# A change to a kernel

A Trainium2 kernel in Tile. Each change is traced through the code before it is run; then its result is given, and at the end why.

## The kernel

This version passes the check below. Parts that the changes do not touch are left out, as marked.

~~~python
from contextlib import ExitStack
import concourse.bass as bass
import concourse.tile as tile
from concourse import mybir
from concourse.masks import make_identity
from concourse._compat import with_exitstack
F32 = mybir.dt.float32
AF = mybir.ActivationFunctionType
ALU = mybir.AluOpType
AX = mybir.AxisListType
PSUM = bass.MemoryType.PSUM
EPS = 1e-6
# ... lines 13 to 36 left out
):
    nc = tc.nc
    B, N, H = x.shape
    S = context.shape[1]
    MLP = w_mlp1.shape[1]
    P = 128
    NH = 16
    HD = H // NH
    KC = H // P
    NF = MLP // P
    HG = P // HD
    TP = 112
    TC = N // TP
    CP = 125
    CC = S // CP
    CH = CC // 2
    PB = 2
    NP = B // PB
# ... lines 55 to 60 stand in the diff
    small = ctx.enter_context(tc.tile_pool(name="small", bufs=4))
    dram = ctx.enter_context(tc.tile_pool(name="dram", bufs=1, space=bass.MemoryType.DRAM))
    ident = const.tile([P, P], F32, name="ident")
    make_identity(nc, ident)
    eps = const.tile([P, 1], F32, name="eps")
    nc.gpsimd.memset(eps, EPS)
    neghalf = const.tile([P, 4], F32, name="neghalf")
    nc.gpsimd.memset(neghalf, -0.5)
    ones = const.tile([P, P], F32, name="ones")
    nc.gpsimd.memset(ones, 1.0)
    nms = []
    for i in range(3):
        t = const.tile([TP, TC, HG, HD], F32, name=f"nm{i}")
        nc.gpsimd.memset(t, 0.0)
        nms.append(t)
    o_mod, o_qkv = 0, 6 * KC
    o_qc = o_qkv + 3 * KC
    o_kvc = o_qc + KC
    o_mlp = o_kvc + 2 * KC
    nbias = o_mlp + NF
    brow = const.tile([nbias, P], F32, name="brow")
    for off, vec in ((o_mod, b_mod), (o_qkv, b_qkv), (o_qc, b_qc), (o_kvc, b_kvc), (o_mlp, b_mlp1)):
        rows = vec.shape[0] // P
        nc.scalar.dma_start(out=brow[off : off + rows, :], in_=vec.rearrange("(r p) -> r p", p=P))
    bcol = const.tile([P, nbias], F32, name="bcol")
    def bias_rows(pool, vec, rows, name):
        t = pool.tile([rows, vec.shape[0]], F32, name=name, bufs=1)
# ... lines 88 to 106 stand in the diff
        return tc.keep_in_program_order(nc.tensor.matmul(*args, **kw))
    def turn(*args):
        return tc.keep_in_program_order(nc.tensor.transpose(*args))
    class Norm:
        def __init__(self, outs, ins, rows):
            self.outs, self.ins, self.rows = outs, ins, rows
            self.mv = small.tile([P, 4, 2], F32, name="mv", bufs=6)
        def stats(self, i):
            r = self.rows
            st = small.tile([P, 6], F32, name="stats")
            nc.vector.bn_stats(st[:r], self.ins[i])
            nc.vector.bn_aggr(self.mv[:r, i, :], st[:r])
        def apply(self):
            r, n = self.rows, len(self.ins)
            rstd = small.tile([P, 4], F32, name="rstd")
            nb = small.tile([P, 4], F32, name="nb")
            nc.gpsimd.tensor_tensor(rstd[:r, :n], self.mv[:r, :n, 1], eps[:r].to_broadcast([r, n]), ALU.add)
            nc.gpsimd.tensor_tensor(rstd[:r, :n], rstd[:r, :n], neghalf[:r, :n], ALU.pow)
            for i in range(n):
                nc.gpsimd.tensor_scalar(
                    nb[:r, i : i + 1], self.mv[:r, i, 0:1], rstd[:r, i : i + 1], -1.0, ALU.mult, ALU.mult
                )
                nc.gpsimd.tensor_scalar(
                    self.outs[i], self.ins[i], rstd[:r, i : i + 1], nb[:r, i : i + 1], ALU.mult, ALU.add
                )
        def all(self):
# ... lines 133 to 215 stand in the diff
            ALU.mult, ALU.add,
        )
    def transpose_pair(pool, psum, xn, p, i_shift, i_scale, k):
        ps = psum.tile([P, 512], F32, name="mm")
        for t in range(PT):
            turn(ps[:, t * TP : (t + 1) * TP], xn[t // TC][:, t % TC, k * P : (k + 1) * P], ident[:TP, :TP])
        xt = pool.tile([P, PN], F32, name="xt", bufs=2 * KC)
        for j in range(PB):
            modulate(ps[:, j * N : (j + 1) * N], xt[:, j * N : (j + 1) * N], PB * p + j, k, i_shift, i_scale)
        return xt
    def max_rows(pool, psum, nm):
        ps = psum.tile([P, 512], F32, name="mm")
        for c in range(TC):
            turn(ps[:, c * TP : (c + 1) * TP], nm[:, c].rearrange("p s d -> p (s d)"), ident[:TP, :TP])
        row = pool.tile([P, N], F32, name="mrow", bufs=2)
        nc.vector.tensor_copy(row, ps[:, :N])
        return row
    def weights_t(pool, psum, row, q_ap, k_ap, chunks, rows, bufs):
        st = psum.tile([P, HG, 512], F32, name="sc")
# ... lines 235 to 242 left out
        for j, kc in enumerate(chunks):
# ... lines 244 to 248 left out
        pt = pool.tile([rows, HG, n * N], F32, name="pt", bufs=bufs)
        nc.scalar.activation(pt, st[:rows, :, : n * N], AF.Exp)
        return pt
    def values(o, pt, v_ap, chunks, rows, first, last):
        for j, kc in enumerate(chunks):
            for what in range(2):
                for s in range(HG):
                    lhs = v_ap(s, kc) if what == 0 else ones[:rows, :HD]
                    mm(
                        o[s * HD : (s + 1) * HD, what * N : (what + 1) * N], lhs,
                        pt[:, s, j * N : (j + 1) * N],
# ... lines 260 to 262 left out
    def normalize(pool, o, dst):
        rinv = pool.tile([P, N], F32, name="rinv", bufs=1)
        nc.vector.reciprocal(rinv, o[:, N : 2 * N])
        nc.vector.tensor_tensor(dst, o[:, :N], rinv, ALU.mult)
    def value_bias(pool, psum, w, vec, o_v, name):
        t = bias_rows(pool, vec, TP, name)
        ps = psum.tile([P, 512], F32, name="mm")
        for g in range(KC):
            rep = small.tile([P, TP], F32, name="rep", bufs=2)
            nc.vector.tensor_copy(rep, bcol[:, o_v + g : o_v + g + 1].to_broadcast([P, TP]))
            mm(ps[:TP, :H], rep, w[:, g, :], start=(g == 0), stop=(g == KC - 1))
        nc.vector.tensor_tensor(t, ps[:TP, :H], t, ALU.add)
        return t
# ... lines 276 to 292 stand in the diff
        xts = {}
        xns = {}
        norms = {}
        gate = {}
        def project_qk(p, m):
# ... lines 298 to 304 stand in the diff
            bm = bcol[:, o_qkv + m : o_qkv + m + 1]
            if m < KC:
                nc.vector.tensor_scalar(t, ps[:, :PN], bm, SCALE, ALU.add, ALU.mult)
            else:
                nc.scalar.activation(t, ps[:, :PN], AF.Identity, bias=bm)
            qk[p, m] = t
        def project_v(p, c):
# ... lines 312 to 318 stand in the diff
            nc.scalar.copy(t, ps[:TP, :H])
            vs[p, c] = t
        def fetch(p):
            for b in range(PB * p, PB * (p + 1)):
                xs[b] = load_x(sa, tokens(x, b), 6)
        def norm_begin(p):
            for b in range(PB * p, PB * (p + 1)):
                xns[b] = sa.tile([TP, TC, H], F32, name="xn", bufs=PB)
                norms[b] = Norm(
                    [xns[b][:, c, :] for c in range(TC)], [xs[b][:, c, :] for c in range(TC)], TP
                )
        def turn_x(p, k):
            xts.setdefault(p, []).append(
                transpose_pair(
                    sa, ps_mm, [xns[PB * p + j] for j in range(PB)], p, i_shift_a, i_scale_a, k
                )
            )
# ... lines 336 to 343 stand in the diff
        def at_slot(p, u, slot, f):
            if p < NP:
                plan.setdefault((p, u, slot), []).append(f)
# ... lines 347 to 356 stand in the diff
                    at_slot(p, 0, 0, lambda n=n: fetch(n))
                at_slot(p, 1, 0, lambda n=n: norm_begin(n))
                for t in range(PT):
                    at_slot(
                        p, 1 + t // 2, t % 2, lambda n=n, t=t: norms[PB * n + t // TC].stats(t % TC)
                    )
                for j in range(PB):
                    at_slot(p, 1 + j, 1, lambda n=n, j=j: norms[PB * n + j].apply())
                for k in range(KC):
                    at_slot(p, 4 + k // 3, 1 - k // 3, lambda n=n, k=k: turn_x(n, k))
                for t in range(PT):
                    at_slot(p, 5 + t // 2, t % 2, lambda n=n, t=t: project_v(n, t))
                at_slot(p, 7, 0, lambda n=n: project_qk(n, 0))
                at_slot(p, 7, 1, lambda n=n: project_qk(n, KC))
        def self_scores(p, g, j, nm):
            sc = ps_s.tile([P, HG, 512], F32, name="sc")
            for c in range(TC):
                for s in range(HG):
                    r = slice(s * HD, (s + 1) * HD)
                    lo = j * N + c * TP
# ... lines 377 to 380 left out
            nc.vector.tensor_reduce(
                nm[:, :, :, 0].rearrange("p c s -> p s c"),
                sc[:TP, :, : TC * N].rearrange("p s (c t) -> p s c t", c=TC),
                AX.X, ALU.max, negate=True,
            )
        def self_weights(p, g, j, row):
            return weights_t(
                sa, ps_s, row,
                lambda s: qk[p, g][s * HD : (s + 1) * HD, j * N : (j + 1) * N],
                lambda s, kc: qk[p, KC + g][
                    s * HD : (s + 1) * HD, j * N + kc * TP : j * N + (kc + 1) * TP
                ],
                range(TC), TP, 2,
            )
        def self_values(p, g, j, pt):
            o = ps_o.tile([P, 512], F32, name="o")
            values(
                o, pt, lambda s, kc: vs[p, j * TC + kc][:, (g * HG + s) * HD : (g * HG + s + 1) * HD],
                range(TC), TP, True, True,
            )
# ... lines 401 to 412 stand in the diff
        project_qk(0, KC)
        for t in range(PT):
            project_v(0, t)
        bproj = value_bias(sa, ps_mm, wproj, b_proj, o_qkv + 2 * KC, "bproj")
        units = [(p, g, j) for p in range(NP) for g in range(KC) for j in range(PB)]
        was = None
        for i, (p, g, j) in enumerate(units):
            u = g * PB + j
            nm = nms[i % 3]
            self_scores(p, g, j, nm)
            run(plan, (p, u, 0))
            if was:
                pt = self_weights(*was, row)
            row = max_rows(sa, ps_mm, nm)
            run(plan, (p, u, 1))
# ... lines 428 to 447 stand in the diff
        kt = {}
# ... lines 449 to 464 stand in the diff
            lo = (c % CH) * CP
# ... lines 466 to 495 stand in the diff
            xns[b] = ca.tile([TP, TC, H], F32, name="xn", bufs=1)
            norms[b] = Norm(
                [xns[b][:, c, :] for c in range(TC)], [xs[b][:, c, :] for c in range(TC)], TP
            )
        def turn_x(b, k):
            if k == 0:
                xt[b] = ca.tile([P, KC, N], F32, name="xt", bufs=2)
            ps = ps_mm.tile([P, 512], F32, name="mm")
            for i in range(2):
                for c in range(TC):
                    lo = i * N + c * TP
                    turn(ps[:, lo : lo + TP], xns[b][:, c, (k + i) * P : (k + i + 1) * P], ident[:TP, :TP])
            nc.scalar.copy(xt[b][:, k : k + 2, :], ps[:, : 2 * N].rearrange("p (k t) -> p k t", k=2))
        def project_q(b, m):
            ps = ps_mm.tile([P, 512], F32, name="mm")
            for k in range(KC):
                mm(
                    ps[:, :N], wqc[:, k, m * P : (m + 1) * P], xt[b][:, k, :],
                    start=(k == 0), stop=(k == KC - 1),
                )
# ... lines 516 to 580 stand in the diff
            def __init__(self, b, g, row):
                self.u, self.row, self.pts = (b, g), row, {}
            def weights(self, n):
                self.pts[n] = cross_weights_t(*self.u, n, self.row)
            def values(self, n):
                if n == 0:
                    self.o = ps_o.tile([P, 512], F32, name="o")
                cross_values(*self.u, n, self.o, self.pts.pop(n))
                if n == CH - 1:
                    b, g = self.u
# ... lines 591 to 616 stand in the diff
        late = None
        for i, (b, g) in enumerate(units):
            part = small.tile([TP, TC, HG, 2], F32, name="part")
            cross_max(b, g, 0, 0, part)
            run(plan, (b, g, 0))
            if late:
                late.weights(0)
# ... lines 624 to 626 left out
            if late:
                late.weights(1)
                late.values(0)
            cross_max(b, g, 1, 0, part)
            run(plan, (b, g, 3))
            if late:
                late.weights(2)
                late.values(1)
            cross_max(b, g, 1, 1, part)
# ... lines 636 to 712 stand in the diff
    "L0_xcond_W_proj", "L0_xcond_b_proj", "L0_xcond_W_qc", "L0_xcond_b_qc",
    "L0_xcond_W_kvc", "L0_xcond_b_kvc", "L0_xcond_W_cproj", "L0_xcond_b_cproj",
    "L0_xcond_W_mlp1", "L0_xcond_b_mlp1", "L0_xcond_W_mlp2", "L0_xcond_b_mlp2",
]
_OUTS = [((16, 224, 512), "float32")]
def kernel(**inputs):
# ... lines 719 to 725 left out
    for name in _INS:
        a = _np.ascontiguousarray(inputs[name])
        arrays[f"in_{name}_dram"] = a
        args.append(nc.dram_tensor(f"in_{name}_dram", a.shape, _mybir.dt.from_np(a.dtype), kind="ExternalInput").ap())
    for i, (shape, dtype) in enumerate(_OUTS):
        dt = _mybir.dt.from_np(_np.dtype(dtype))
        args.append(nc.dram_tensor(f"out_{i}_dram", shape, dt, kind="ExternalOutput").ap())
# ... lines 733 to 737 left out
~~~

## The check

Each version is built for the chip and then run in the instruction-level simulator with its race detector on. The run must end, and the outputs must be finite and agree with the reference within bounds. A version can fail by a data race, a semaphore race, a deadlock, NaN or inf, wrong values, a read of memory that it has not written, or a refusal by the build. The simulator fills memory that was never written with NaN and refuses most reads of bytes that still belong to an earlier tile. Tile gives a tile its slot at its first write; tiles of one tag take their slots in the order in which the code first writes them, while other ready work may be reordered; a deadlock over slots is found when the kernel is built.

## Change 1, to the kernel above

~~~diff
--- before.py
+++ after.py
@@ -55,6 +55,11 @@
     PT = PB * TC
     HS = CH * CP
     PN = PB * N
+    GB = 4
+    NG = B // GB
+    GT = GB * N
+    GC = GT // P
+    HT = GT // 2
     SCALE = float(HD) ** -0.5
     assert N == TC * TP and S == CC * CP and PN <= 512 and TC * N <= 512
     const = ctx.enter_context(tc.tile_pool(name="const", bufs=1))
@@ -88,19 +93,19 @@
         nc.scalar.dma_start(out=t, in_=vec.partition_broadcast(rows))
         return t
     mod_t = const.tile([P, 4 * KC, B], F32, name="mod_t")
-    gates = const.tile([B, 2, H], F32, name="gates")
     i_shift_a, i_scale_a, i_shift_m, i_scale_m = 0, KC, 2 * KC, 3 * KC
     x_self = [dram.tile([TP, TC, H], F32, name=f"x_self{b}") for b in range(B)]
-    x_cross = [dram.tile([TP, TC, H], F32, name=f"x_cross{b}") for b in range(B)]
+    x_cross = [dram.tile([GT, H], F32, name=f"x_cross{q}") for q in range(NG)]
+    gate_d = [dram.tile([B, H], F32, name=f"gate_d{i}") for i in range(2)]
     def load_x(pool, src, bufs):
         t = pool.tile([TP, TC, H], F32, name="x", bufs=bufs)
         nc.sync.dma_start(out=t, in_=src)
         return t
     def tokens(dram_x, b):
         return dram_x[b].rearrange("(c p) d -> p c d", p=TP)
-    def load_w(pool, w, name):
+    def load_w(pool, w, name, bufs=1):
         kc = w.shape[0] // P
-        t = pool.tile([P, kc, w.shape[1]], F32, name=name, bufs=1)
+        t = pool.tile([P, kc, w.shape[1]], F32, name=name, bufs=bufs)
         nc.sync.dma_start(out=t, in_=w.rearrange("(k p) n -> p k n", p=P))
         return t
     def mm(*args, **kw):
@@ -133,83 +138,85 @@
             for i in range(len(self.ins)):
                 self.stats(i)
             self.apply()
-    def gate_rows(pool, psum, which, b):
-        sel = small.tile([B, TP], F32, name="sel", bufs=2)
-        nc.vector.tensor_copy(sel, ident[:B, b : b + 1].to_broadcast([B, TP]))
-        ps = psum.tile([P, 512], F32, name="mm")
-        mm(ps[:TP, :H], sel, gates[:, which, :], start=True, stop=True)
-        g = pool.tile([TP, H], F32, name="gate", bufs=2)
-        nc.scalar.copy(g, ps[:TP, :H])
+    def gate_rows(pool, which, lo, n):
+        g = pool.tile([n, H], F32, name="gate", bufs=3)
+        at = lo
+        while at < lo + n:
+            b = at // N
+            to = min((b + 1) * N, lo + n)
+            nc.sync.dma_start(out=g[at - lo : to - lo, :], in_=gate_d[which][b].partition_broadcast(to - at))
+            at = to
         return g
     def add_to_x(pool, ps, x_ap, bias, gate):
-        t = pool.tile([TP, H], F32, name="upd", bufs=2)
+        r = ps.shape[0]
+        t = pool.tile([r, H], F32, name="upd", bufs=2)
         nc.vector.tensor_tensor(t, ps, bias, ALU.add)
         if gate is not None:
             nc.gpsimd.tensor_tensor(t, t, gate, ALU.mult)
         nc.gpsimd.tensor_tensor(x_ap, x_ap, t, ALU.add)
-    def project_heads(psum, a_t, w, lo):
-        ps = psum.tile([P, 512], F32, name="mm")
+    def project_heads(ps, a_t, w, lo):
         for g in range(KC):
             mm(ps[:TP, :H], a_t[g][:, lo : lo + TP], w[:, g, :], start=(g == 0), stop=(g == KC - 1))
         return ps[:TP, :H]
-    cross_weights = ExitStack()
     self_pools = ExitStack()
     ws = self_pools.enter_context(tc.tile_pool(name="w_self", bufs=1))
     sa = self_pools.enter_context(tc.tile_pool(name="sa", bufs=3))
+    mod_pool = ExitStack()
+    mp = mod_pool.enter_context(tc.tile_pool(name="mod", bufs=2, side="right"))
+    attention_psum = ExitStack()
+    ps_s = attention_psum.enter_context(tc.tile_pool(name="at_s", bufs=1, space=PSUM))
+    ps_mm = attention_psum.enter_context(tc.tile_pool(name="at_mm", bufs=3, space=PSUM))
+    ps_o = attention_psum.enter_context(tc.tile_pool(name="at_o", bufs=1, space=PSUM))
     xs = {}
-    with tc.tile_pool(name="mod", bufs=2, side="right") as mp, tc.tile_pool(name="mod_ps", bufs=2, space=PSUM) as mps:
-        c_in = mp.tile([B, H], F32, name="c_in", bufs=1)
-        nc.scalar.dma_start(out=c_in, in_=cond)
-        bg = mp.tile([B, 2, H], F32, name="bg", bufs=1)
-        for i in range(2):
-            lo = (2 + 3 * i) * H
-            nc.scalar.dma_start(out=bg[:, i, :], in_=b_mod[lo : lo + H].partition_broadcast(B))
-        w_part = []
-        for i in range(6):
-            wt = mp.tile([P, KC, H], F32, name="w_mod", bufs=5)
-            nc.sync.dma_start(
-                out=wt, in_=w_mod[:, i * H : (i + 1) * H].rearrange("(k p) n -> p k n", p=P)
-            )
-            w_part.append(wt)
-            if i == 2:
-                for b in range(PB):
-                    xs[b] = load_x(sa, tokens(x, b), 6)
-        c_act = mp.tile([B, H], F32, name="c_act", bufs=1)
-        nc.scalar.activation(c_act, c_in, AF.Silu)
-        ps = mps.tile([P, 512], F32, name="tr")
-        nc.tensor.transpose(ps[:, :nbias], brow, ident[:nbias, :nbias])
-        nc.vector.tensor_copy(bcol, ps[:, :nbias])
-        for i in (1, 4):
-            sl = bcol[:, o_mod + i * KC : o_mod + (i + 1) * KC]
-            nc.vector.tensor_scalar(sl, sl, 1.0, None, ALU.add)
-        c_t = mp.tile([P, KC, B], F32, name="c_t", bufs=1)
-        ps = mps.tile([P, 512], F32, name="tr")
-        for k in range(KC):
-            nc.tensor.transpose(ps[:, k * B : (k + 1) * B], c_act[:, k * P : (k + 1) * P], ident[:B, :B])
-        nc.vector.tensor_copy(c_t.rearrange("p k b -> p (k b)"), ps[:, : KC * B])
-        for i in range(6):
-            ps = mps.tile([P, 512], F32, name="mod_mm")
-            if i % 3 == 2:
+    w_part = {}
+    def load_part(i):
+        w_part[i] = load_w(mp, w_mod[:, i * H : (i + 1) * H], "w_mod", 2)
+    c_in = mp.tile([B, H], F32, name="c_in", bufs=1)
+    nc.scalar.dma_start(out=c_in, in_=cond)
+    load_part(0)
+    for b in range(PB):
+        xs[b] = load_x(sa, tokens(x, b), 6)
+    load_part(1)
+    wq, wk, wv = (load_w(ws, w_qkv[:, i * H : (i + 1) * H], f"wqkv{i}") for i in range(3))
+    bg = mp.tile([B, 2, H], F32, name="bg", bufs=1)
+    for i in range(2):
+        lo = (2 + 3 * i) * H
+        nc.scalar.dma_start(out=bg[:, i, :], in_=b_mod[lo : lo + H].partition_broadcast(B))
+    c_act = mp.tile([B, H], F32, name="c_act", bufs=1)
+    nc.scalar.activation(c_act, c_in, AF.Silu)
+    c_t = mp.tile([P, KC, B], F32, name="c_t", bufs=1)
+    ps = ps_mm.tile([P, 512], F32, name="mm")
+    for k in range(KC):
+        turn(ps[:, k * B : (k + 1) * B], c_act[:, k * P : (k + 1) * P], ident[:B, :B])
+    nc.vector.tensor_copy(c_t.rearrange("p k b -> p (k b)"), ps[:, : KC * B])
+    ps = ps_mm.tile([P, 512], F32, name="mm")
+    turn(ps[:, :nbias], brow, ident[:nbias, :nbias])
+    nc.vector.tensor_copy(bcol, ps[:, :nbias])
+    for i in (1, 4):
+        sl = bcol[:, o_mod + i * KC : o_mod + (i + 1) * KC]
+        nc.vector.tensor_scalar(sl, sl, 1.0, None, ALU.add)
+    def make_part(i):
+        w = w_part[i]
+        ps = ps_mm.tile([P, 512], F32, name="mm")
+        if i % 3 == 2:
+            for k in range(KC):
+                mm(ps[:B, :H], c_t[:, k, :], w[:, k, :], start=(k == 0), stop=(k == KC - 1))
+            g = mp.tile([B, H], F32, name="gates", bufs=1)
+            nc.vector.tensor_tensor(g, ps[:B, :H], bg[:, i // 3, :], ALU.add)
+            nc.sync.dma_start(out=gate_d[i // 3], in_=g)
+        else:
+            slot = (i // 3) * 2 + i % 3
+            for m in range(KC):
                 for k in range(KC):
-                    nc.tensor.matmul(
-                        ps[:B, :H], c_t[:, k, :], w_part[i][:, k, :], start=(k == 0), stop=(k == KC - 1)
+                    mm(
+                        ps[:, m * B : (m + 1) * B], w[:, k, m * P : (m + 1) * P], c_t[:, k, :],
+                        start=(k == 0), stop=(k == KC - 1),
                     )
-                nc.vector.tensor_tensor(gates[:, i // 3, :], ps[:B, :H], bg[:, i // 3, :], ALU.add)
-            else:
-                slot = (i // 3) * 2 + i % 3
-                for m in range(KC):
-                    for k in range(KC):
-                        nc.tensor.matmul(
-                            ps[:, m * B : (m + 1) * B],
-                            w_part[i][:, k, m * P : (m + 1) * P],
-                            c_t[:, k, :],
-                            start=(k == 0), stop=(k == KC - 1),
-                        )
-                for m in range(KC):
-                    nc.vector.tensor_scalar(
-                        mod_t[:, slot * KC + m, :], ps[:, m * B : (m + 1) * B],
-                        bcol[:, o_mod + i * KC + m : o_mod + i * KC + m + 1], None, ALU.add,
-                    )
+            for m in range(KC):
+                nc.vector.tensor_scalar(
+                    mod_t[:, slot * KC + m, :], ps[:, m * B : (m + 1) * B],
+                    bcol[:, o_mod + i * KC + m : o_mod + i * KC + m + 1], None, ALU.add,
+                )
     def modulate(psum_ap, dst, b, k, i_shift, i_scale):
         nc.vector.tensor_scalar(
             dst, psum_ap, mod_t[:, i_scale + k, b : b + 1], mod_t[:, i_shift + k, b : b + 1],
@@ -276,17 +283,28 @@
     def run(plan, key):
         for f in plan.pop(key, ()):
             f()
-    with (
-        tc.tile_pool(name="sa_s", bufs=1, space=PSUM) as ps_s,
-        tc.tile_pool(name="sa_mm", bufs=3, space=PSUM) as ps_mm,
-        tc.tile_pool(name="sa_o", bufs=1, space=PSUM) as ps_o,
-    ):
-        wc_pool = cross_weights.enter_context(tc.tile_pool(name="w_cross", bufs=1, side="right"))
-        wqkv = load_w(ws, w_qkv, "wqkv")
-        wproj = load_w(ws, w_proj, "wproj")
-        wqc = load_w(wc_pool, w_qc, "wqc")
-        wkvc = load_w(wc_pool, w_kvc, "wkvc")
-        wcproj = load_w(wc_pool, w_cproj, "wcproj")
+    cx = {}
+    cnorms = {}
+    def load_ctx(b, hf):
+        for c in range(hf * CH, (hf + 1) * CH):
+            t = cw["cx"].tile([CP, H], F32, name="cx")
+            nc.sync.dma_start(out=t, in_=context[b, c * CP : (c + 1) * CP, :])
+            cx[b, c] = t
+        ts = [cx[b, c] for c in range(hf * CH, (hf + 1) * CH)]
+        cnorms[b, hf] = Norm(ts, ts, CP)
+    cross_weights = ExitStack()
+    context_pools = ExitStack()
+    cw = {}
+    def load_cross():
+        mod_pool.close()
+        p = cross_weights.enter_context(tc.tile_pool(name="w_cross", bufs=1, side="right"))
+        cw["qc"] = load_w(p, w_qc, "wqc")
+        cw["proj"] = load_w(p, w_cproj, "wcproj")
+        cw["mx"] = cross_weights.enter_context(tc.tile_pool(name="mx", bufs=4, side="right"))
+        p = context_pools.enter_context(tc.tile_pool(name="w_kv", bufs=1, side="right"))
+        cw["k"], cw["v"] = (load_w(p, w_kvc[:, i * H : (i + 1) * H], f"wkvc{i}") for i in range(2))
+        cw["cx"] = context_pools.enter_context(tc.tile_pool(name="cx", bufs=2 * CH, side="right"))
+    if True:
         qk = {}
         vs = {}
         at = {}
@@ -298,7 +316,7 @@
             ps = ps_mm.tile([P, 512], F32, name="mm")
             for k in range(KC):
                 mm(
-                    ps[:, :PN], wqkv[:, k, m * P : (m + 1) * P], xts[p][k],
+                    ps[:, :PN], (wq, wk)[m // KC][:, k, (m % KC) * P : (m % KC + 1) * P], xts[p][k],
                     start=(k == 0), stop=(k == KC - 1),
                 )
             t = sa.tile([P, PN], F32, name="qk", bufs=6)
@@ -312,7 +330,7 @@
             ps = ps_mm.tile([P, 512], F32, name="mm")
             for k in range(KC):
                 mm(
-                    ps[:TP, :H], xts[p][k][:, c * TP : (c + 1) * TP], wqkv[:, k, 2 * H : 3 * H],
+                    ps[:TP, :H], xts[p][k][:, c * TP : (c + 1) * TP], wv[:, k, :],
                     start=(k == 0), stop=(k == KC - 1),
                 )
             t = sa.tile([TP, H], F32, name="v", bufs=2 * PT)
@@ -336,8 +354,8 @@
         def project(p, t):
             b, c = PB * p + t // TC, t % TC
             if c == 0:
-                gate[b] = gate_rows(sa, ps_mm, 0, b)
-            add_to_x(sa, project_heads(ps_mm, at[p], wproj, t * TP), xs[b][:, c, :], bproj, gate[b])
+                gate[b] = gate_rows(sa, 0, b * N, TP)
+            add_to_x(sa, project_heads(ps_mm.tile([P, 512], F32, name="mm"), at[p], wproj, t * TP), xs[b][:, c, :], bproj, gate[b])
             if c == TC - 1:
                 nc.sync.dma_start(out=x_self[b], in_=xs[b])
         plan = {}
@@ -347,10 +365,21 @@
         for p in range(NP):
             for g in range(1, KC):
                 at_slot(p, 2 * g - 2, 0, lambda p=p, g=g: project_qk(p, g))
-                at_slot(p, 2 * g - 2, 1, lambda p=p, g=g: project_qk(p, KC + g))
+                at_slot(
+                    p, 2 * g - 2 + (p == NP - 1), 1 - (p == NP - 1), lambda p=p, g=g: project_qk(p, KC + g)
+                )
             if p:
                 for t in range(PT):
-                    at_slot(p, 1 + t // 2 * 2, t % 2, lambda p=p, t=t: project(p - 1, t))
+                    u, slot = (1 + t // 2 * 2, t % 2) if p < NP - 1 else ((3, 1), (5, 1), (6, 0), (7, 0))[t]
+                    at_slot(p, u, slot, lambda p=p, t=t: project(p - 1, t))
+            else:
+                at_slot(p, 1, 0, lambda: make_part(2))
+                at_slot(p, 1, 1, lambda: make_part(3))
+                at_slot(p, 1, 1, lambda: load_part(4))
+                at_slot(p, 1, 1, lambda: load_part(5))
+                at_slot(p, 3, 0, lambda: make_part(4))
+                at_slot(p, 3, 1, lambda: make_part(5))
+                at_slot(p, 3, 1, load_cross)
             n = p + 1
             if n < NP:
                 if n > 1:
@@ -401,12 +430,17 @@
             if g == 0 and j == 0:
                 at[p] = []
             if j == 0:
-                at[p].append(sa.tile([P, PN], F32, name="at", bufs=KC + 2))
+                at[p].append(sa.tile([P, PN], F32, name="at", bufs=2 * KC))
             normalize(sa, o, at[p][g][:, j * N : (j + 1) * N])
-        fetch(1)
         norm_begin(0)
         for j in range(PB):
             norms[j].all()
+        make_part(0)
+        make_part(1)
+        load_part(2)
+        load_part(3)
+        fetch(1)
+        wproj = load_w(ws, w_proj, "wproj")
         for k in range(KC):
             turn_x(0, k)
         project_qk(0, 0)
@@ -428,20 +462,59 @@
             if was:
                 self_values(*was, pt)
             was = (p, g, j)
+            if i == len(units) - 4:
+                for hf in range(2):
+                    load_ctx(0, hf)
+                    cnorms[0, hf].all()
         self_values(*was, self_weights(*was, row))
         for t in range(PT):
             project(NP - 1, t)
         assert not plan
     self_pools.close()
-    with (
-        tc.tile_pool(name="ca", bufs=2) as ca,
-        tc.tile_pool(name="ca_s", bufs=1, space=PSUM) as ps_s,
-        tc.tile_pool(name="ca_mm", bufs=3, space=PSUM) as ps_mm,
-        tc.tile_pool(name="ca_o", bufs=1, space=PSUM) as ps_o,
-    ):
+    mlp_in = ExitStack()
+    mlp = {}
+    mx = {}
+    def mlp_begin():
+        context_pools.close()
+        p = mlp_in.enter_context(tc.tile_pool(name="ml_in", bufs=1, side="right", reuse_waits="tile"))
+        mlp["in"] = p
+        mlp["w1"] = [load_w(p, w_mlp1[:, i * H : (i + 1) * H], f"w1_{i}") for i in range(MLP // H)]
+    def mlp_load(i):
+        q, c = divmod(i, GC)
+        mx[i] = cw["mx"].tile([P, H], F32, name="mx")
+        nc.sync.dma_start(out=mx[i], in_=x_cross[q][c * P : (c + 1) * P, :])
+    def mlp_norm(i):
+        Norm([mx[i]], [mx[i]], P).all()
+    def mlp_turn(psum, i):
+        q, c = divmod(i, GC)
+        if c == 0:
+            mlp["xt"] = [mlp["in"].tile([P, GT], F32, name=f"mxt{k}") for k in range(KC)]
+        xn = mx.pop(i)
+        ps = psum.tile([P, 512], F32, name="mm")
+        for k in range(KC):
+            turn(ps[:, k * P : (k + 1) * P], xn[:, k * P : (k + 1) * P], ident)
+        lo, hi = c * P, (c + 1) * P
+        while lo < hi:
+            b = lo // N
+            to = min((b + 1) * N, hi)
+            for k in range(KC):
+                at = (k - c) * P
+                modulate(
+                    ps[:, at + lo : at + to], mlp["xt"][k][:, lo:to], q * GB + b, k, i_shift_m, i_scale_m
+                )
+            lo = to
+    def mlp_1(ps, m, half):
+        w, lo = mlp["w1"][m // KC], (m % KC) * P
+        for k in range(KC):
+            mm(
+                ps[:, :HT], w[:, k, lo : lo + P], mlp["xt"][k][:, half * HT : (half + 1) * HT],
+                start=(k == 0), stop=(k == KC - 1),
+            )
+    wqc, wcproj, wkc, wvc = cw["qc"], cw["proj"], cw["k"], cw["v"]
+    cxt_pool = context_pools.enter_context(tc.tile_pool(name="cxt", bufs=4, side="right", reuse_waits="tile"))
+    with tc.tile_pool(name="ca", bufs=2, reuse_waits="tile") as ca:
         xs = {}
         xns = {}
-        cx = {}
         cxt = {}
         xt = {}
         qt = {}
@@ -449,16 +522,9 @@
         vt = {}
         at = {}
         norms = {}
-        def load_ctx(b, hf):
-            for c in range(hf * CH, (hf + 1) * CH):
-                t = ca.tile([CP, H], F32, name="cx", bufs=2 * CH)
-                nc.sync.dma_start(out=t, in_=context[b, c * CP : (c + 1) * CP, :])
-                cx[b, c] = t
-            ts = [cx[b, c] for c in range(hf * CH, (hf + 1) * CH)]
-            norms[b, hf] = Norm(ts, ts, CP)
         def turn_ctx(b, c):
             if c % CH == 0:
-                cxt[b, c // CH] = ca.tile([P, KC, HS], F32, name="cxt", bufs=2)
+                cxt[b, c // CH] = cxt_pool.tile([P, KC, HS], F32, name="cxt")
             ps = ps_mm.tile([P, 512], F32, name="mm")
             for k in range(KC):
                 turn(ps[:, k * CP : (k + 1) * CP], cx[b, c][:, k * P : (k + 1) * P], ident[:CP, :CP])
@@ -466,30 +532,29 @@
             nc.scalar.copy(
                 cxt[b, c // CH][:, :, lo : lo + CP], ps[:, : KC * CP].rearrange("p (k t) -> p k t", k=KC)
             )
-        def project_k(b, hf, m):
-            if hf == 0 and m == 0:
-                kt[b] = ca.tile([P, KC, S], F32, name="kt", bufs=2)
+        def project_k(b, m, hf):
+            if hf == 0:
+                kt[b, m] = ca.tile([P, S], F32, name="kt", bufs=3)
             ps = ps_mm.tile([P, 512], F32, name="mm")
             for k in range(KC):
                 mm(
-                    ps[:, :HS], wkvc[:, k, m * P : (m + 1) * P], cxt[b, hf][:, k, :],
+                    ps[:, :HS], wkc[:, k, m * P : (m + 1) * P], cxt[b, hf][:, k, :],
                     start=(k == 0), stop=(k == KC - 1),
                 )
             nc.scalar.activation(
-                kt[b][:, m, hf * HS : (hf + 1) * HS], ps[:, :HS], AF.Identity,
+                kt[b, m][:, hf * HS : (hf + 1) * HS], ps[:, :HS], AF.Identity,
                 bias=bcol[:, o_kvc + m : o_kvc + m + 1],
             )
         def project_v(b, c):
-            if c == 0:
-                vt[b] = ca.tile([CP, CC, H], F32, name="vt", bufs=2)
+            vt[b, c] = ca.tile([CP, H], F32, name="vt", bufs=2 * CC)
             ps = ps_mm.tile([P, 512], F32, name="mm")
             lo = (c % CH) * CP
             for k in range(KC):
                 mm(
-                    ps[:CP, :H], cxt[b, c // CH][:, k, lo : lo + CP], wkvc[:, k, H : 2 * H],
+                    ps[:CP, :H], cxt[b, c // CH][:, k, lo : lo + CP], wvc[:, k, :],
                     start=(k == 0), stop=(k == KC - 1),
                 )
-            nc.scalar.copy(vt[b][:, c, :], ps[:CP, :H])
+            nc.scalar.copy(vt[b, c], ps[:CP, :H])
         def fetch(b):
             xs[b] = load_x(ca, x_self[b], 4)
         def norm_begin(b):
@@ -516,65 +581,81 @@
             t = ca.tile([P, N], F32, name="qt", bufs=3)
             nc.vector.tensor_scalar(t, ps[:, :N], bcol[:, o_qc + m : o_qc + m + 1], SCALE, ALU.add, ALU.mult)
             qt[b, m] = t
-        def project(b, c):
-            add_to_x(ca, project_heads(ps_mm, at[b], wcproj, c * TP), xs[b][:, c, :], bcproj, None)
+        def project(b, c, ps=None):
+            if ps is None:
+                ps = ps_mm.tile([P, 512], F32, name="mm")
+            add_to_x(ca, project_heads(ps, at[b], wcproj, c * TP), xs[b][:, c, :], bcproj, None)
             if c == TC - 1:
-                nc.sync.dma_start(out=x_cross[b], in_=xs[b])
+                lo = b % GB * N
+                nc.sync.dma_start(
+                    out=x_cross[b // GB][lo : lo + N, :].rearrange("(c p) d -> p c d", p=TP), in_=xs[b]
+                )
         plan = {}
         def at_slot(b, g, slot, f):
             plan.setdefault((b, g, slot), []).append(f)
         for b in range(B):
-            for g in range(1, KC):
-                at_slot(b, g - 1, (0, 4, 4)[g - 1], lambda b=b, g=g: project_q(b, g))
+            n = b + 1
+            for g in range(KC):
+                f, m = (b, g + 1) if g < KC - 1 else (n, 0)
+                if f < B:
+                    for hf in range(2):
+                        at_slot(b, g, 2 * hf, lambda f=f, m=m, hf=hf: project_k(f, m, hf))
+                    at_slot(b, g, 4, lambda f=f, m=m: project_q(f, m))
             if b:
                 at_slot(b, 1, 3, lambda b=b: project(b - 1, 0))
-                at_slot(b, 2, 0, lambda b=b: project(b - 1, 1))
-            n = b + 1
+                at_slot(b, 2, 4, lambda b=b: project(b - 1, 1))
+            else:
+                for c in range(CC):
+                    at_slot(0, 0, c // 2 + 1, lambda c=c: project_v(0, c))
             if n < B:
                 for c in range(CH):
-                    at_slot(b, 0, 0, lambda n=n, c=c: turn_ctx(n, c))
-                    at_slot(b, 1, 2, lambda n=n, c=c: turn_ctx(n, CH + c))
-                for m in range(KC):
-                    at_slot(b, 0, 1 + m, lambda n=n, m=m: project_k(n, 0, m))
-                    at_slot(b, 2 + m // 3, (1 + m) % 4 if m < 3 else 0, lambda n=n, m=m: project_k(n, 1, m))
-                for c in range(CH):
-                    at_slot(b, 1, c, lambda n=n, c=c: project_v(n, c))
-                    at_slot(b, 3, 1 + c, lambda n=n, c=c: project_v(n, CH + c))
-                at_slot(b, 1, 0, lambda n=n: fetch(n))
+                    at_slot(b, 0, 1, lambda n=n, c=c: turn_ctx(n, c))
+                    at_slot(b, 1, 4, lambda n=n, c=c: turn_ctx(n, CH + c))
+                for c, (u, slot) in enumerate(((0, 3), (1, 1), (2, 1), (2, 3), (3, 1), (3, 3))):
+                    at_slot(b, u, slot, lambda n=n, c=c: project_v(n, c))
+                at_slot(b, 0, 4, lambda n=n: fetch(n))
                 at_slot(b, 1, 3, lambda n=n: norm_begin(n))
                 at_slot(b, 1, 3, lambda n=n: norms[n].stats(0))
                 at_slot(b, 1, 4, lambda n=n: norms[n].stats(1))
                 at_slot(b, 1, 4, lambda n=n: norms[n].apply())
                 for k in range(0, KC, 2):
-                    at_slot(b, 3, 2, lambda n=n, k=k: turn_x(n, k))
-                at_slot(b, 3, 4, lambda n=n: project_q(n, 0))
+                    at_slot(b, 3, k, lambda n=n, k=k: turn_x(n, k))
+            if n == B:
+                for c in range(4):
+                    at_slot(b, 1, c, lambda c=c: mlp_load(c))
+                    at_slot(b, 2, c, lambda c=c: mlp_norm(c))
+                at_slot(b, 2, 4, mlp_begin)
+                for c in range(GC - 1):
+                    slot = (0, 0, 1, 2, 3, 4)[c]
+                    at_slot(b, 3, slot, lambda c=c: mlp_turn(ps_mm, c))
+                    if 4 + c < GC:
+                        at_slot(b, 3, slot, lambda c=c: mlp_load(4 + c))
+                        at_slot(b, 3, slot + 1, lambda c=c: mlp_norm(4 + c))
             if b + 2 < B:
-                at_slot(b, 0, 1, lambda b=b: load_ctx(b + 2, 0))
-                at_slot(b, 1, 3, lambda b=b: load_ctx(b + 2, 1))
-                for c in range(CH):
-                    at_slot(b, 2, c, lambda b=b, c=c: norms[b + 2, 0].stats(c))
-                    at_slot(b, 3, c, lambda b=b, c=c: norms[b + 2, 1].stats(c))
-                at_slot(b, 2, 3, lambda b=b: norms[b + 2, 0].apply())
-                at_slot(b, 3, 3, lambda b=b: norms[b + 2, 1].apply())
+                for hf in range(2):
+                    at_slot(b, (0, 1)[hf], (2, 4)[hf], lambda b=b, hf=hf: load_ctx(b + 2, hf))
+                    for c in range(CH):
+                        at_slot(b, 2 + hf, c, lambda b=b, hf=hf, c=c: cnorms[b + 2, hf].stats(c))
+                    at_slot(b, 2 + hf, 3, lambda b=b, hf=hf: cnorms[b + 2, hf].apply())
         def cross_max(b, g, c, hf, part):
             sc = ps_s.tile([P, HG, 512], F32, name="sc")
             for s in range(HG):
                 r = slice(s * HD, (s + 1) * HD)
                 mm(
                     sc[:TP, s, :HS], qt[b, g][r, c * TP : (c + 1) * TP],
-                    kt[b][r, g, hf * HS : (hf + 1) * HS], start=True, stop=True,
+                    kt[b, g][r, hf * HS : (hf + 1) * HS], start=True, stop=True,
                 )
             nc.vector.tensor_reduce(part[:, c, :, hf], sc[:TP, :, :HS], AX.X, ALU.max, negate=True)
         def cross_weights_t(b, g, n, row):
             return weights_t(
                 ca, ps_s, row,
                 lambda s: qt[b, g][s * HD : (s + 1) * HD, :],
-                lambda s, kc: kt[b][s * HD : (s + 1) * HD, g, kc * CP : (kc + 1) * CP],
+                lambda s, kc: kt[b, g][s * HD : (s + 1) * HD, kc * CP : (kc + 1) * CP],
                 (2 * n, 2 * n + 1), CP, 3,
             )
         def cross_values(b, g, n, o, pt):
             values(
-                o, pt, lambda s, kc: vt[b][:, kc, (g * HG + s) * HD : (g * HG + s + 1) * HD],
+                o, pt, lambda s, kc: vt[b, kc][:, (g * HG + s) * HD : (g * HG + s + 1) * HD],
                 (2 * n, 2 * n + 1), CP, n == 0, n == CH - 1,
             )
         class Late:
@@ -591,26 +672,18 @@
                     t = ca.tile([P, N], F32, name="at", bufs=KC + 2)
                     normalize(ca, self.o, t)
                     at.setdefault(b, []).append(t)
-        load_ctx(0, 0)
-        load_ctx(0, 1)
         fetch(0)
         norm_begin(0)
+        norms[0].all()
         for hf in range(2):
-            norms[0, hf].all()
-            if hf == 0:
-                norms[0].all()
             for c in range(hf * CH, (hf + 1) * CH):
                 turn_ctx(0, c)
-            if B > 1:
-                load_ctx(1, hf)
-            for m in range(KC):
-                project_k(0, hf, m)
-            for c in range(hf * CH, (hf + 1) * CH):
-                project_v(0, c)
+            load_ctx(1, hf)
+            project_k(0, 0, hf)
         for k in range(0, KC, 2):
             turn_x(0, k)
         for hf in range(2):
-            norms[1, hf].all()
+            cnorms[1, hf].all()
         project_q(0, 0)
         bcproj = value_bias(ca, ps_mm, wcproj, b_cproj, o_kvc + KC, "bcproj")
         units = [(b, g) for b in range(B) for g in range(KC)]
@@ -636,77 +709,82 @@
             nm = nms[i % 3]
             nc.vector.tensor_reduce(nm[:, :, :, 0], part, AX.X, ALU.min)
             run(plan, (b, g, 4))
-            row = max_rows(ca, ps_mm, nm)
             if late:
                 late.values(2)
-            late = Late(b, g, row)
+            late = Late(b, g, max_rows(ca, ps_mm, nm))
+        early = {}
         for n in range(CH):
             late.weights(n)
+            if n == 0:
+                mlp_turn(ps_mm, GC - 1)
+            early[n, 0] = ps_mm.tile([P, 512], F32, name="mm")
+            mlp_1(early[n, 0], n, 0)
             late.values(n)
+        sc = ps_s.tile([P, HG, 512], F32, name="sc")
+        for m in range(2):
+            early[m, 1] = sc[:, TC + m, :]
+            mlp_1(early[m, 1], m, 1)
         for c in range(TC):
-            project(B - 1, c)
+            project(B - 1, c, sc[:, c, :])
         assert not plan
-    cross_weights.close()
-    with (
-        tc.tile_pool(name="w_mlp", bufs=1) as wm,
-        tc.tile_pool(name="ml", bufs=2) as ml,
-        tc.tile_pool(name="ml_h", bufs=3, space=PSUM) as ps_h,
-        tc.tile_pool(name="ml_mm", bufs=4, space=PSUM) as ps_mm,
-    ):
-        w1 = []
-        for i in range(MLP // H):
-            t = wm.tile([P, KC, H], F32, name=f"w1_{i}")
-            nc.sync.dma_start(
-                out=t, in_=w_mlp1[:, i * H : (i + 1) * H].rearrange("(k p) n -> p k n", p=P)
-            )
-            w1.append(t)
-        w2 = []
-        for i in range(MLP // H):
-            t = wm.tile([P, KC, H], F32, name=f"w2_{i}")
-            nc.sync.dma_start(
-                out=t, in_=w_mlp2[i * H : (i + 1) * H, :].rearrange("(k p) n -> p k n", p=P)
-            )
-            w2.append(t)
-        bmlp2 = bias_rows(ml, b_mlp2, TP, "bmlp2")
-        xs = {}
-        def mlp_in(p):
-            xns = []
-            for b in range(PB * p, PB * (p + 1)):
-                xs[b] = load_x(ml, x_cross[b], 2 * PB)
-                xn = ml.tile([TP, TC, H], F32, name="xn", bufs=PB)
-                Norm([xn[:, c, :] for c in range(TC)], [xs[b][:, c, :] for c in range(TC)], TP).all()
-                xns.append(xn)
-            return [transpose_pair(ml, ps_mm, xns, p, i_shift_m, i_scale_m, k) for k in range(KC)]
-        xt = mlp_in(0)
-        for p in range(NP):
-            hs = []
-            for m in range(NF):
-                ps = ps_h.tile([P, PN], F32, name="h_ps")
-                w, lo = w1[m // KC], (m % KC) * P
-                for k in range(KC):
-                    mm(
-                        ps, w[:, k, lo : lo + P], xt[k], start=(k == 0), stop=(k == KC - 1)
-                    )
-                t = ml.tile([P, PN], F32, name="h", bufs=NF + 4)
-                nc.scalar.activation(
-                    t, ps, AF.Gelu_apprx_tanh, bias=bcol[:, o_mlp + m : o_mlp + m + 1]
-                )
-                hs.append(t)
-            if p + 1 < NP:
-                xt = mlp_in(p + 1)
-            for j in range(PB):
-                b = PB * p + j
-                gate = gate_rows(ml, ps_mm, 1, b)
-                for c in range(TC):
+    with tc.tile_pool(name="ml", bufs=3, reuse_waits="tile") as ml:
+        hs = {}
+        def gelu(ps, m, half):
+            if half == 0:
+                hs[m] = ml.tile([P, GT], F32, name="h", bufs=NF + 1)
+            nc.scalar.activation(
+                hs[m][:, half * HT : (half + 1) * HT], ps[:, :HT], AF.Gelu_apprx_tanh,
+                bias=bcol[:, o_mlp + m : o_mlp + m + 1],
+            )
+        for (m, half), ps in early.items():
+            gelu(ps, m, half)
+        attention_psum.close()
+        w2 = [load_w(ml, w_mlp2[i * H : (i + 1) * H, :], f"w2_{i}") for i in range(MLP // H)]
+        bmlp2 = bias_rows(ml, b_mlp2, P, "bmlp2")
+        resid = {}
+        def fetch(i):
+            if i < NG * GC:
+                q, c = divmod(i, GC)
+                t = ml.tile([P, H], F32, name="xr")
+                nc.sync.dma_start(out=t, in_=x_cross[q][c * P : (c + 1) * P, :])
+                resid[i] = t, gate_rows(ml, 1, i * P, P)
+        fetch(0)
+        fetch(1)
+        with (
+            tc.tile_pool(name="ml_h", bufs=4, space=PSUM, reuse_waits="tile") as ps_h,
+            tc.tile_pool(name="ml_mm", bufs=4, space=PSUM, reuse_waits="tile") as ps_mm,
+        ):
+            for q in range(NG):
+                for m in range(NF):
+                    for half in range(2):
+                        if q or (m, half) not in early:
+                            ps = ps_h.tile([P, 512], F32, name="h_ps")
+                            mlp_1(ps, m, half)
+                            gelu(ps, m, half)
+                more = q + 1 < NG
+                if more:
+                    mlp_load((q + 1) * GC)
+                    mlp_load((q + 1) * GC + 1)
+                for c in range(GC):
+                    i = q * GC + c
+                    if more:
+                        if c + 2 < GC:
+                            mlp_load(i + GC + 2)
+                        mlp_norm(i + GC)
                     ps = ps_mm.tile([P, 512], F32, name="mm")
-                    lo = j * N + c * TP
                     for m in range(NF):
                         mm(
-                            ps[:TP, :H], hs[m][:, lo : lo + TP], w2[m // KC][:, m % KC, :],
+                            ps[:, :H], hs[m][:, c * P : (c + 1) * P], w2[m // KC][:, m % KC, :],
                             start=(m == 0), stop=(m == NF - 1),
                         )
-                    add_to_x(ml, ps[:TP, :H], xs[b][:, c, :], bmlp2, gate)
-                nc.sync.dma_start(out=out[b].rearrange("(c p) d -> p c d", p=TP), in_=xs[b])
+                    fetch(i + 2)
+                    if more:
+                        mlp_turn(ps_mm, i + GC)
+                    x_r, gate = resid.pop(i)
+                    add_to_x(ml, ps[:, :H], x_r, bmlp2, gate)
+                    nc.sync.dma_start(out=out.flatten_outer_dims()[i * P : (i + 1) * P, :], in_=x_r)
+    mlp_in.close()
+    cross_weights.close()
 _INS = [
     "x", "cond_1024", "ctx_1024",
     "L0_xcond_W_mod", "L0_xcond_b_mod", "L0_xcond_W_qkv", "L0_xcond_b_qkv",
~~~

### Trace

**Step 1. Hunks in order.** Values used: B=16, N=224, H=512, KC=4, TP=112, TC=2, PB=2, PN=448, NP=8. The three `late.weights` calls and six `project_v` slots imply CH=3, CC=6, S=750, HS=375.
- Constants: GB=4, NG=4, GT=896, GC=7, HT=448.
- DRAM: `x_cross` becomes 4 tiles [896,512]; `gate_d` replaces SBUF `gates`; `load_w` gains `bufs`.
- `gate_rows` becomes broadcast DMAs; `add_to_x` takes its rows from `ps`; `project_heads` is handed its bank.
- Modulation: `w_mod` has 2 slots; `load_part`/`make_part`; one PSUM set `at_s`(4)+`at_mm`(3)+`at_o`(1)=8 banks.
- `load_ctx`, `load_cross`: right-side pools `w_cross`, `mx`, `w_kv`, `cx`.
- Self attention: split `wq/wk/wv`, moved slots, `at` 8 slots.
- Cross: `kt` per head group (3), `vt` per chunk (12), `cxt` (4), new plan, early MLP work.
- MLP: groups of 896 tokens in 7 chunks, `h` 17 slots, `xr`/`gate` 3.

**Step 2. Modulation weights.** `w_mod` has 2 slots. Parts 0 and 1 load, `make_part(0)` and `(1)` read them, and 2 and 3 follow. At (0,1,0) and (0,1,1) parts 2 and 3 are consumed and 4 and 5 load; (0,3,0) and (0,3,1) consume those, then `load_cross` closes `mod`. No load waits on a later reader. `mod_t` slot is `(i // 3) * 2 + i % 3`: 0,1,2,3 for i=0,1,3,4, matching the `i_shift`/`i_scale` offsets. `bcol` is filled and incremented by 1 before `make_part(0)`.

**Step 3. Gates.** Does a gate get read before it is written? `gate_d[0]` is written at (0,1,0) and first read by `project(0,0)` at p=1. `gate_d[1]` is written at (0,3,1) and first read in the MLP. For rows 128..255, `gate_rows` writes g[0:96] from b=0 and g[96:128] from b=1; the last chunk starts at 3456 and ends at 3584 = 16·224. Every row is covered.

**Step 4. Self attention slots.** `at` takes 4 tiles a pair with 8 slots. For p=7 `project(6, t)` runs at (3,1),(5,1),(6,0),(7,0), while `at[7]` takes only the other four. `x` has 6 slots: pairs p-1, p, p+1, and `fetch` is absent at p=7. For p=7, `project_qk(p, KC+g)` moves to u=2g-1 slot 0, while `self_scores` first needs it at u=2g. It is written in time.

**Step 5. SBUF in the self phase, near the limit, in bytes.** `ws`: 4·8192=32768. `sa`: x 24576, xn 8192, xt 14336, qk 10752, v 16384, at 14336, pt 14336, mrow 1792, rinv 896, upd 4096, gate 6144, bproj 2048 = 117888. Right: w_cross 16384, mx 8192, w_kv 16384, cx 12288 = 53248. const: ident 512, eps 32, neghalf 32, ones 512, nm 3072, brow 512, bcol 256, mod_t 1024 = 5952. small: mv 192, stats 128, rstd 128, nb 128, rep 896, part 256 = 1728. The sum is 211584. The Trainium skill's SBUF page gives 224 KiB less 16 KiB scratch, about 208 KiB. It fits by about 1,200 bytes, provided the omitted lines allocate nothing more. This is the tightest count.

**Step 6. Other space.** Cross: `ca` about 99.6 KB, right side 77248 with `cxt` at 24000, plus about 7.7 KB; about 185 KB. MLP: `ml` 112128 plus right 71680 plus 7.7 KB; about 191 KB. PSUM in the MLP is 4+4 banks after `attention_psum.close()`. All fit.

**Step 7. `kt` and `qt`.** Unit j's `kt` is first written in unit j-1 slot 0 and needs the slot of j-3, whose last reader is the late `weights(2)` in unit j-2. `qt` is written in slot 4 of unit j-1 under the same bound. First trip: `project_k(0, 0, hf)` in the prologue; last: (15,2,0) and (15,2,2) for m=3. f=16 is skipped.

**Step 8. `vt`.** Twelve slots. `vt[2,0]` is the 13th, at (1,0,3), and needs `vt[0,0]` free. Its last reader is the late unit (0,3)'s `values(0)`, which the code places before `run(plan, (b, g, 3))`. PE order permits it, so no cycle. `vt[0,0..5]` are planned at (0,0,1..3), ahead of `vt[1,0]` at (0,0,3), and unit 0's values run only in unit 1. Slots 1 and 2 lie in omitted lines; `assert not plan` demands that both run.

**Step 9. `cxt` and `cx`.** `cxt[2,0]` at (1,0,1) reuses `cxt[0,0]`, last read at (0,2,0). `cxt[n,1]` is turned at (b,1,4), before `project_v(n,3)` at (2,3) and `project_k(n,0,1)` at (3,2). `load_ctx(b+2,1)` at (1,4) is appended after the turns of chunks 3 to 5, so the six `cx` slots free in order. Stats and apply at (2,·) and (3,·) precede the next batch's turns.

**Step 10. Is `context_pools.close()` too early?** It runs at (15,2,4). The last `wkc`/`cxt` reader is `project_k(15,3,1)` at (15,2,2); V ended in b=14. The right stack closes cxt, cx, w_kv, leaving mx on top, then opens `ml_in`: proper nesting.

**Step 11. Early MLP chunks.** `mlp_load(0..3)` fill the four `mx` slots at unit 1, norms run at unit 2. In unit 3, `mlp_turn(0)` pops before `mlp_load(4)`. Norms 4,5,6 fall at slots 1,1,2; turns 4,5 at 3,4; turn 6 follows in the tail. `x_cross[0]` rows come from batches 0..3, written long before. Modulate columns for chunk 1: 128..224 from b=0 and 224..256 from b=1, PSUM column `k*P + lo - c*P`.

**Step 12. Tail PSUM.** `early[0..2,0]` hold all three `mm` banks to the end. Could anything later want `mm`? `late.weights` uses `sc`, `values` uses `o`, and `project(B - 1, c, sc[:, c, :])` is given banks 0 and 1 of `sc`; `early[m,1]` takes banks 2 and 3. No request remains, so no deadlock. Half 0 reads 448 columns, covered by chunks 0..3; half 1 comes after turn 6. `early` inserts (m,0) before (m,1), so `hs[m]` exists; (2,1) is computed in the loop.

**Step 13. MLP loop.** `h` has 17 slots: q=1's second tile waits on q=0's finished matmuls. `mxt` is rewritten only after all `mlp_1` of the group. `mx` holds at most 3; `fetch(i + 2)` reuses the slot of i-1, whose output DMA is already issued. Rebound `fetch`, `xs` and `ps_mm` do not affect old plans, as both are empty; `mlp_turn` takes its pool as an argument.

**Step 14. Weighing.** No fault was found. The riskiest new accesses are the three held `mm` banks in the tail, closed by `project(B - 1, c, sc[:, c, :])`, and the self-phase space, closed by the margin of about 1,200 bytes. The remaining risk is a refusal over space. The forecast is a pass.

Verdict before the run: it passes the check (chance of passing: 82 in 100).

### Result

The version passed the check.

## Why change 1 passed

A near version deadlocked:

~~~text
DeadlockException: Deadlock detected!
Tile rep_5298 (needed by I-5299, InstTensorCopy from kernel.py::279) is waiting for a slot of tag 'rep' (without tag= or offset=, a tile's tag is its name) of pool 'small' (bufs=2); all of that tag's slots are held by rep_5292, rep_5295.
Tile cx_5185 (needed by I-5186, InstDMACopy from kernel.py::291) is waiting for a slot of tag 'cx' (without tag= or offset=, a tile's tag is its name) of pool 'cx' (bufs=6); all of that tag's slots are held by cx_4821, cx_4823, cx_4825, cx_4847, cx_4849, cx_4851.
[cut]
~~~

From that version to this one:

~~~diff
--- before.py
+++ after.py
@@ -431,5 +431,5 @@
                 at[p] = []
             if j == 0:
-                at[p].append(sa.tile([P, PN], F32, name="at", bufs=KC + 2))
+                at[p].append(sa.tile([P, PN], F32, name="at", bufs=2 * KC))
             normalize(sa, o, at[p][g][:, j * N : (j + 1) * N])
         norm_begin(0)
~~~

The place most likely to break is the `at` tag in the last pair. Change 1 moves `project(6, t)` to `((3, 1), (5, 1), (6, 0), (7, 0))[t]`, and every `project` reads all four `at[6]` tiles, so none is free before unit 7.

`self_values` runs one unit late, so `at[7][0..3]` are first written in units 1, 3, 5 and 7. With `bufs=KC + 2` = 6, `at[6]` and `at[7][0..1]` fill the tag. `at[7][2]`, written at the end of unit 5, then needs a slot that `project(6, 3)` frees in unit 7. Its `normalize` also holds the only `o` bank, which unit 6's values need. Their matmuls go through `mm`, which keeps program order, ahead of `project(6, 3)`: a cycle.

`bufs=2 * KC` = 8 gives `at[7]` the four slots of `at[5]`, finished with in pair 6.

The printed message names only `rep` and `cx`, likely waits downstream of this cycle. That `at` is the root rests on the one-line difference; its entry may be in the cut part.

Before change 1, six slots sufficed: all projections ran in units 1 and 3, before the third tile in unit 5. The deciding rule, slot at first write in code order, is Tile's, applied when the kernel is built.

On a chip. No chip run of this version is shown, and a pass in the simulator leaves that open.

The trace in hindsight. The forecast was right. Step 4 decided it: eight `at` slots, late projections of pair 6, and "`at[7]` takes only the other four". It did not count that six would fail at unit 5, and step 14 ranked the `mm` banks and space as riskier instead.

Step 6 is false in "`cxt` at 24000": 6000 bytes pad to 6016, so four tiles take 24064 and the right side 77312. The fit is unaffected.

Step 5 recounts to 211584, about 1,200 bytes under about 212,800. Its `bcol` size and step 13's 17 `h` slots assume MLP = 2048, which is not printed. Steps 5 and 8 rest partly on omitted lines. The pass settles the builder's space doubt and the tail's bank order in the simulator.

To carry over. When a change delays the readers of a rotating tile, recount its slots for the pair with the moved schedule: old tiles still to be read plus new tiles written before the last old read. Include the last pair's special slots.
